# A change to a kernel

A Trainium2 kernel in Tile. Each change is traced through the code before it is run; then its result is given, and at the end why.

## The inputs

From the reference program:

~~~python
kernel_name = 'mk_adaln_attn_ffn_d2_seqx_r4_682ef0'
~~~

The reference program's inputs, by name, type and shape:

~~~text
x: float32 [2, 1024, 256]
cond_8: float32 [2, 8]
L0_cond_weight: float32 [8, 256, 256]
L0_cond_mask: float32 [256, 256]
L0_cond_bias: float32 [256]
L0_attn_wq: float32 [2, 256, 128]
L0_attn_wk: float32 [2, 256, 128]
L0_attn_wv: float32 [2, 256, 128]
L0_attn_wo: float32 [256, 256]
L0_cond2_W_up: float32 [8, 512, 256]
L0_cond2_b_up: float32 [8, 512]
L0_cond2_W_gate: float32 [8, 512, 256]
L0_cond2_b_gate: float32 [8, 512]
L0_cond2_W_down: float32 [8, 256, 512]
L0_cond2_b_down: float32 [8, 256]
L0_ffn_Wg: float32 [8, 256]
L0_ffn_W1: float32 [8, 256, 1024]
L0_ffn_W2: float32 [8, 512, 256]
L1_cond_skill_gate: float32 [8, 256, 1024]
L1_cond_skill_up: float32 [8, 256, 1024]
L1_cond_skill_down: float32 [8, 1024, 256]
L1_cond_shared_gate: float32 [256, 1024]
L1_cond_shared_up: float32 [256, 1024]
L1_cond_shared_down: float32 [1024, 256]
L1_attn_Wg: float32 [256, 256]
L1_attn_bg: float32 [256]
L1_attn_Wc: float32 [256, 256]
L1_attn_bc: float32 [256]
L1_cond2_W_base: float32 [256, 256]
L1_cond2_b_base: float32 [256]
L1_cond2_As: float32 [8, 16, 256]
L1_cond2_Bs: float32 [8, 256, 16]
L1_ffn_W1: float32 [1024, 256]
L1_ffn_b1: float32 [1024]
L1_ffn_W2: float32 [256, 1024]
L1_ffn_b2: float32 [256]
~~~

## The kernel

This version passes the check below.

~~~python
from contextlib import ExitStack
import numpy as np
import concourse.bass as bass
import concourse.tile as tile
from concourse import mybir
from concourse.masks import make_identity
F32 = mybir.dt.float32
F16 = mybir.dt.float16
BF = mybir.dt.bfloat16
U32 = mybir.dt.uint32
AF = mybir.ActivationFunctionType
ALU = mybir.AluOpType
AX = mybir.AxisListType
PSUM = bass.MemoryType.PSUM
DRAM = bass.MemoryType.DRAM
P = 128
NT = 2048
TC = 4
CW = 512
E = 8
CAP = 640
NSC = 9216
def body(tc, A, out, dbg=None):
    nc = tc.nc
    act, dve, pool, pe = nc.scalar, nc.vector, nc.gpsimd, nc.tensor
    def opn(name, **kw):
        es = ExitStack()
        return es, es.enter_context(tc.tile_pool(name=name, bufs=1, reuse_waits="tile", **kw))
    s_cp, cp = opn("cp", side="left")
    s_wp, wp = opn("wp", side="left")
    s_dp = ExitStack()
    dp = s_dp.enter_context(tc.tile_pool(name="dp", bufs=1, space=DRAM))
    s_pt, pt = opn("pt", space=PSUM)
    s_ps, pss = opn("pss", space=PSUM)
    s_b0, lb0 = opn("lb0", side="left")
    s_b1, lb1 = opn("lb1", side="left")
    lb = (lb0, lb1)
    s_a1, la1 = opn("la1", side="right")
    s_a2, la2 = opn("la2", side="right")
    def dump(name, ap):
        if dbg is not None and name in dbg:
            nc.sync.dma_start(dbg[name], ap)
    PT = [pt, 3]
    def psum(name, shape=(P, CW), dt=F32):
        return PT[0].tile(list(shape), dt, tag="t", name=name, bufs=PT[1])
    def mm3(ps, terms, start=True, stop=True):
        n = len(terms)
        for i, (wh, wl, ah, al) in enumerate(terms):
            pe.matmul(ps, lhsT=wh, rhs=ah, start=start and i == 0, stop=False)
            pe.matmul(ps, lhsT=wl, rhs=ah, start=False, stop=False)
        for i, (wh, wl, ah, al) in enumerate(terms):
            pe.matmul(ps, lhsT=wh, rhs=al, start=False, stop=stop and i == n - 1)
    def raw_tile(name):
        return wp.tile([P, 1024], F32, tag="raw", name=name, bufs=4)
    def pair_tile(p, tag, name, bufs):
        return p.tile([P, 2, 2, CW], F16, tag=tag, name=name, bufs=bufs)
    def split_w(hi, lo, src, scale, eng=None):
        if eng is pool:
            pool.tensor_scalar_mul(src, src, scale)
            act.copy(hi, src)
            pool.tensor_tensor(lo, src, hi, ALU.subtract)
            return
        act.activation(hi, src, AF.Copy, scale=scale)
        dve.scalar_tensor_tensor(lo, src, scale, hi, ALU.mult, ALU.subtract)
    def split_ps(dst, m, ps, bias=None, scale=1.0, cols=slice(0, CW)):
        hi, lo = dst[:, m, 0, cols], dst[:, m, 1, cols]
        if bias is not None:
            act.activation(hi, ps, AF.Identity, bias=bias)
            dve.scalar_tensor_tensor(lo, ps, bias, hi, ALU.add, ALU.subtract)
        else:
            act.activation(hi, ps, AF.Copy, scale=scale)
            dve.scalar_tensor_tensor(lo, ps, scale, hi, ALU.mult, ALU.subtract)
    def split_sb(dst, m, src, eng=None, cols=slice(0, CW)):
        act.copy(dst[:, m, 0, cols], src)
        (eng or dve).tensor_tensor(dst[:, m, 1, cols], src, dst[:, m, 0, cols], ALU.subtract)
    fl = lambda a: a.rearrange("p k o -> p (k o)")
    condbc = cp.tile([P, 2, E], F32, name="condbc")
    nc.sync.dma_start(fl(condbc), A["cond"].rearrange("b g -> (b g)").partition_broadcast(P))
    xres = []
    for t in range(TC):
        x_t = cp.tile([P, 2, CW], F32, name=f"xres{t}")
        xres.append(x_t)
    wraw = []
    for g2 in range(4):
        r = raw_tile(f"wc{g2}")
        for i in range(2):
            nc.sync.dma_start(
                r[:, i * 512:(i + 1) * 512], A["wc"][:, g2 * 1024 + i * 512:g2 * 1024 + (i + 1) * 512])
        wraw.append(r)
    qr0 = la1.tile([P, 1024], F32, tag="pf", name="qr0", bufs=2)
    qr1 = la1.tile([P, 1024], F32, tag="pf", name="qr1", bufs=2)
    nc.sync.dma_start(qr0[:, 0:512], A["wqkvm"][:, 0:512])
    for m in range(2):
        nc.sync.dma_start(xres[0][:, m], A["xT"][:, m, 0:CW])
    pb = cp.tile([P, 18], F32, name="pb")
    nc.sync.dma_start(pb, A["pb"])
    nc.sync.dma_start(qr0[:, 512:1024], A["wqkvm"][:, 512:1024])
    nc.sync.dma_start(qr1, A["wqkvm"][:, 1024:2048])
    rope = la2.tile([P, 3, 8, 32], F32, name="rope")
    nc.sync.dma_start(rope.rearrange("p a t i -> p (a t i)"), A["rope"])
    for t in range(1, TC):
        nc.sync.dma_start(xres[t], A["xT"][:, :, t * CW:(t + 1) * CW])
    ident = cp.tile([P, P], F32, name="ident")
    make_identity(nc, ident)
    identb = cp.tile([P, P], BF, name="identb")
    pool.tensor_copy(identb, ident)
    cmask = cp.tile([P, P], BF, name="cmask")
    pool.memset(cmask, 0.0)
    pool.affine_select(out=cmask, in_=cmask, pattern=[[-1, P]], compare_op=ALU.is_ge,
                       fill=-1e30, base=0, channel_multiplier=1)
    tri = cp.tile([P, P], BF, name="tri")
    pool.memset(tri, 1.0)
    pool.affine_select(out=tri, in_=tri, pattern=[[1, P]], compare_op=ALU.is_gt,
                       fill=0.0, base=0, channel_multiplier=-1)
    c64 = cp.tile([64, P], F16, name="c64")
    pool.memset(c64, 64.0)
    onesb = cp.tile([P, P], BF, name="onesb")
    pool.memset(onesb, 1.0)
    zero = cp.tile([P, 256], F16, name="zero")
    pool.memset(zero, 0.0)
    xe = dp.tile([NSC, 512], F16, name="xe")
    eo = dp.tile([E * CAP, 256], F32, name="eo")
    zrow = xe[0:E * CAP].rearrange("(e p n) (g f) -> e p (n g) f", e=E, p=P, g=2)
    def zero_init(e):
        nc.sync.dma_start(zrow[e], zero.unsqueeze(1).to_broadcast([P, 2 * CAP // P, 256]))
    wb = []
    wt0 = la1.tile([P, 1024], F32, tag="ph", name="wt0", bufs=3)
    wt1 = la1.tile([P, 1024], F32, tag="ph", name="wt1", bufs=3)
    def w_bot(b):
        h = la2.tile([P, 2, 256], F16, name=f"wbh{b}")
        l = la2.tile([P, 2, 256], F16, name=f"wbl{b}")
        for k in range(2):
            acc = wt0[:, b * 512 + k * 256:b * 512 + (k + 1) * 256]
            for g in range(E):
                src = wraw[g // 2][:, (g % 2) * 512 + k * 256:(g % 2) * 512 + (k + 1) * 256]
                y = condbc[:, b, g:g + 1]
                if b == 0 and (k == 0 or g > 4):
                    if g == 0:
                        dve.tensor_scalar(acc, src, y, None, ALU.mult)
                    else:
                        dve.scalar_tensor_tensor(acc, src, y, acc, ALU.mult, ALU.add)
                elif g == 0:
                    act.activation(acc, src, AF.Copy, scale=y)
                else:
                    tmp = wt1[:, (g % 4) * 256:(g % 4 + 1) * 256]
                    act.activation(tmp, src, AF.Copy, scale=y)
                    pool.tensor_tensor(acc, acc, tmp, ALU.add)
        for k in range(2):
            acc = wt0[:, b * 512 + k * 256:b * 512 + (k + 1) * 256]
            dve.scalar_tensor_tensor(acc, acc, 32.0, qr0[:, k * 256:(k + 1) * 256], ALU.mult, ALU.mult)
            act.copy(h[:, k], acc)
            dve.tensor_tensor(l[:, k], acc, h[:, k], ALU.subtract)
        wb.append((h, l))
    w_bot(0)
    bs = cp.tile([P, 18], F32, name="bs")
    act.mul(bs[:, 0:2], pb[:, 0:2], 32.0)
    act.mul(bs[:, 2:4], pb[:, 2:4], 0.5)
    act.mul(bs[:, 6:8], pb[:, 6:8], 64.0)
    wqh = la2.tile([P, 2, 768], F16, name="wqh")
    wql = la2.tile([P, 2, 768], F16, name="wql")
    split_w(wqh[:, 0, 0:512], wql[:, 0, 0:512], qr0[:, 512:1024], 16.0)
    split_w(wqh[:, 0, 512:768], wql[:, 0, 512:768], qr1[:, 0:256], 16.0)
    split_w(wqh[:, 1], wql[:, 1], qr1[:, 256:1024], 16.0)
    QK, VS, OS, PO, MX, LT = {}, {}, {}, {}, {}, [None]
    x1s = [None] * TC
    SQ = (0,3)
    LQ = []
    def qkv(t):
        b, j = t // 2, t % 2
        if j == 0:
            QK[b] = la1.tile([P, 4, 2, 1024], F16, tag="qk", name=f"qk{b}", bufs=2)
            VS[b] = la1.tile([P, 8, 2, 256], F16, tag="vs", name=f"vs{b}", bufs=2)
        xs = pair_tile(la2, "x0", f"x0s{t}", 1)
        for m in range(2):
            split_sb(xs, m, xres[t][:, m], dve if t == 0 else pool)
        hs = pair_tile(la2, "hs", f"hs{t}", 2)
        for mo in range(2):
            ps = psum(f"pc{t}{mo}")
            osl = slice(mo * P, (mo + 1) * P)
            h, l = wb[b]
            mm3(ps, [(h[:, k, osl], l[:, k, osl], xs[:, k, 0], xs[:, k, 1]) for k in range(2)])
            split_ps(hs, mo, ps, bias=bs[:, mo:mo + 1])
        dump(f"hs{t}", hs)
        vs = VS[b]
        for tb in range(4):
            kc = 4 * j + tb
            tsl = slice(tb * P, (tb + 1) * P)
            hp_ = [(hs[:, k, 0, tsl], hs[:, k, 1, tsl]) for k in range(2)]
            big = pss.tile([P, 1024], F32, tag="s", name=f"pa{t}{tb}", bufs=2) if t in SQ and tb % 2 else None
            ps = psum(f"pq{t}{tb}") if big is None else big[:, 0:CW]
            mm3(ps, [(*hp_[k], wqh[:, k, 0:512], wql[:, k, 0:512]) for k in range(2)])
            pv = ps.rearrange("p (h d) -> p h d", h=4)
            pr = pv[:, :, 0:64].rearrange("p h (e i) -> p h e i", e=2)
            ra = la2.tile([P, 4, 2, 32], F32, tag="ra", name="ra", bufs=2)
            rb = la2.tile([P, 4, 2, 32], F32, tag="rb", name="rb", bufs=2)
            cs_ = rope[:, 0, kc].unsqueeze(1).unsqueeze(1).to_broadcast([P, 4, 2, 32])
            sn_ = rope[:, 1:3, kc].unsqueeze(1).to_broadcast([P, 4, 2, 32])
            dve.tensor_tensor(ra, pr, cs_, ALU.mult)
            dve.tensor_tensor(rb, pr[:, :, ::-1, :], sn_, ALU.mult)
            lp_ = pool.tensor_tensor(ra, ra, rb, ALU.add)
            qh = la2.tile([P, 4, 2, P], F16, tag="qh", name="qh", bufs=2)
            rv = ra.rearrange("p h e i -> p h (e i)")
            act.copy(qh[:, :, 0, 0:64], rv)
            pool.tensor_tensor(qh[:, :, 1, 0:64], rv, qh[:, :, 0, 0:64], ALU.subtract)
            act.activation(qh[:, :, 0, 64:128], pv[:, :, 64:128], AF.Copy, scale=1.0 / 64)
            dve.scalar_tensor_tensor(qh[:, :, 1, 64:128], pv[:, :, 64:128], 1.0 / 64, qh[:, :, 0, 64:128], ALU.mult, ALU.subtract)
            tr = nc.sync.dma_start_transpose(QK[b].rearrange("p a l t -> p (a l) t")[:, :, kc * P:(kc + 1) * P],
                                        qh.rearrange("p h l d -> p (h l d)"))
            LT[0] = tr = tr.ins
            if t < 2:
                with tc.issue_after(tr):
                    zero_init(4 * t + tb)
            ps = psum(f"pv{t}{tb}", (P, 256)) if big is None else big[:, CW:CW + 256]
            mm3(ps, [(*hp_[k], wqh[:, k, 512:768], wql[:, k, 512:768]) for k in range(2)])
            LQ[:] = [lp_.ins, act.activation(vs[:, kc, 0], ps, AF.Copy, scale=1.0 / 64).ins]
            dve.scalar_tensor_tensor(vs[:, kc, 1], ps, 1.0 / 64, vs[:, kc, 0], ALU.mult, ALU.subtract)
    SC = 1.0 / (64.0 * 128.0)
    LN256 = 5.545177444479562
    def att_scores(b, qt, heads):
        nk = (qt + 1) * P
        nh = len(heads)
        qsl = slice(qt * P, (qt + 1) * P)
        s = pss.tile([P, 1024], F32, tag="s", name=f"s{b}{qt}{heads[0]}", bufs=2)
        for i, hd in enumerate(heads):
            qs, ks = QK[b][:, hd], QK[b][:, 2 + hd]
            for c0 in range(0, nk, CW):
                c1 = min(nk, c0 + CW)
                last = c1 == nk
                o = s[:, i * CW + c0:i * CW + c1]
                pe.matmul(o, lhsT=qs[:, 0, qsl], rhs=ks[:, 0, c0:c1], start=True, stop=False)
                pe.matmul(o, lhsT=qs[:, 0, qsl], rhs=ks[:, 1, c0:c1], start=False, stop=False)
                pe.matmul(o, lhsT=qs[:, 1, qsl], rhs=ks[:, 0, c0:c1], start=False, stop=not last)
                if last:
                    pe.matmul(s[:, i * CW + nk - P:i * CW + nk], lhsT=identb, rhs=cmask, start=False, stop=True)
        if heads[0] == 0:
            MX[b, qt] = la1.tile([P, 4, 2], F32, tag="mx", name=f"mx{b}{qt}", bufs=4)
        mx = MX[b, qt]
        h0 = heads[0]
        if nh == 2:
            dve.tensor_reduce(mx[:, 0], s.rearrange("p (h n) -> p h n", h=2)[:, :, 0:nk], AX.X, ALU.max)
        else:
            dve.tensor_reduce(mx[:, 0, h0:h0 + 1], s[:, 0:nk], AX.X, ALU.max)
        dve.tensor_scalar(mx[:, 1, h0:h0 + nh], mx[:, 0, h0:h0 + nh], -SC, LN256, ALU.mult, ALU.add)
        pf = la1.tile([P, 1024], F32, tag="pf", name="pf", bufs=2)
        ph = la1.tile([P, 2048], F16, tag="ph", name="ph", bufs=3)
        phv = ph[:, 0:nh * 2 * nk].rearrange("p (h l n) -> p h l n", h=nh, l=2)
        pfv = pf[:, 0:nh * nk].rearrange("p (h n) -> p h n", h=nh)
        for i, hd in enumerate(heads):
            act.activation(pfv[:, i], s[:, i * CW:i * CW + nk], AF.Exp, bias=mx[:, 1, hd:hd + 1], scale=SC,
                           accum_out=mx[:, 2, hd:hd + 1])
        act.copy(phv[:, :, 0], pfv)
        half = 0 if nh * nk < 512 else (nk * 5 // 8 // 32 * 32 if nh == 1 else nk // 2)
        if half:
            dve.tensor_tensor(phv[:, :, 1, 0:half], pfv[:, :, 0:half], phv[:, :, 0, 0:half], ALU.subtract)
        pool.tensor_tensor(phv[:, :, 1, half:nk], pfv[:, :, half:nk], phv[:, :, 0, half:nk], ALU.subtract)
        pT = la1.tile([P, 16, P], F16, tag="pT", name="pT", bufs=3)
        nc.sync.dma_start_transpose(pT[:, 0:nh * 2 * (qt + 1)], ph[:, 0:nh * 2 * nk])
        return pT
    def att_out(b, qt, heads, pT):
        vs = VS[b]
        if (b, qt // 4) not in OS:
            OS[b, qt // 4] = pair_tile(la1, "os", f"os{b}{qt // 4}", 2)
        if heads[0] == 0:
            PO[b, qt] = pss.tile([P, 2, P], F32, tag="o", name=f"po{b}{qt}", bufs=1)
        po = PO[b, qt]
        n = qt + 1
        for i, hd in enumerate(heads):
            vsl = slice(hd * P, (hd + 1) * P)
            o = i * 2 * n
            mm3(po[:, hd], [(pT[:, o + kc], pT[:, o + n + kc], vs[:, kc, 0, vsl], vs[:, kc, 1, vsl]) for kc in range(n)])
        if heads[-1] == 1:
            mx = MX[b, qt]
            dve.reciprocal(mx[:, 3], mx[:, 2])
            on = la1.tile([P, 2, P], F32, tag="on", name=f"on{b}{qt}", bufs=1)
            oq = la1.tile([P, 2, 2, P], F16, tag="oq", name=f"oq{b}{qt}", bufs=2)
            dve.tensor_tensor(on, po, mx[:, 3].unsqueeze(2).to_broadcast([P, 2, P]), ALU.mult)
            act.copy(oq[:, :, 0], on)
            dve.tensor_tensor(oq[:, :, 1], on, oq[:, :, 0], ALU.subtract)
            dst = OS[b, qt // 4].rearrange("p h l q -> p (h l) q")[:, :, (qt % 4) * P:(qt % 4 + 1) * P]
            nc.sync.dma_start_transpose(dst, oq.rearrange("p h l q -> p (h l q)"))
    def att_proj(b, j, cols):
        t = 2 * b + j
        os_ = OS[b, j]
        if x1s[t] is None:
            x1s[t] = pair_tile(lb[b], "x1", f"x1s{t}", 2)
        for mo in range(2):
            ps = pss.tile([P, CW], F32, tag="o", name=f"pw{t}{mo}{cols.start}", bufs=1)[:, cols]
            osl = slice(mo * P, (mo + 1) * P)
            mm3(ps, [(woh[:, k, osl], wol[:, k, osl], os_[:, k, 0, cols], os_[:, k, 1, cols]) for k in range(2)])
            xr = xres[t][:, mo, cols]
            dve.scalar_tensor_tensor(xr, ps, 1.0 / 128, xr, ALU.mult, ALU.add)
            split_sb(x1s[t], mo, xr, cols=cols)
        if cols.stop == CW:
            dump(f"x1_{t}", xres[t])
    def attention(b, order, lag=2):
        seq = []
        for qt in order:
            seq += [(qt, (0, 1))] if qt < 4 else [(qt, (0,)), (qt, (1,))]
        pts = {}
        for i in range(len(seq) + lag):
            if i < len(seq):
                pts[i] = att_scores(b, *seq[i])
            if i >= lag:
                qt, heads = seq[i - lag]
                att_out(b, qt, heads, pts.pop(i - lag))
                if heads[-1] == 1:
                    j, r4 = qt // 4, qt % 4
                    if (b, j) == (1, 1):
                        if r4 % 2:
                            att_proj(b, j, slice((r4 - 1) * P, (r4 + 1) * P))
                    elif r4 == 3:
                        att_proj(b, j, slice(0, CW))
    qkv(0)
    lq0 = LQ[:]
    w_bot(1)
    qkv(1)
    r = raw_tile("rwo")
    woh = la1.tile([P, 2, 256], F16, name="woh")
    wol = la1.tile([P, 2, 256], F16, name="wol")
    with tc.issue_after(LT[0]):
        nc.sync.dma_start(r[:, 0:512], A["wo"])
    split_w(fl(woh), fl(wol), r[:, 0:512], 16.0)
    lt1 = LT[0]
    attention(0, range(8))
    qkv(2)
    qkv(3)
    s_a2.close()
    s_c2, hp = opn("hp", side="left")
    WgT = cp.tile([P, 2, E], F32, name="WgT")
    nc.sync.dma_start(WgT, A["WgT"])
    iota8 = cp.tile([P, E], F32, name="iota8")
    nc.sync.dma_start(iota8, A["iota8"].partition_broadcast(P))
    trash = cp.tile([P, 2, 16], F32, name="trash")
    nc.sync.dma_start(trash, A["trash"])
    gidx = cp.tile([P, 2, 16], U32, name="gidx")
    gates = cp.tile([P, 2, 16], F32, name="gates")
    cum = cp.tile([P, 17, E], BF, name="cum")
    dve.memset(cum[:, 0], 0.0)
    scat = []
    c2w = {}
    CE = (dve,pool)
    def c2_weights(b):
        lp = lb[b]
        r = nc.sync.value_load(cix[0:1, b, 0:1], min_val=0, max_val=7)
        bpk = lp.tile([P, 266], F32, name=f"bpk{b}")
        nc.sync.dma_start(bpk, A["bpk"][bass.ds(r, 1)].rearrange("o p f -> p (o f)"))
        wsp = lp.tile([P, 4096], F16, name=f"c2w{b}")
        wdn_hi = lp.tile([P, 4, 264], F16, name=f"wdnh{b}")
        wdn_lo = lp.tile([P, 4, 264], F16, name=f"wdnl{b}")
        for c in range(4):
            rw = raw_tile(f"c2r{b}{c}")
            nc.sync.dma_start(rw, A["c2"][bass.ds(r, 1), :, c * 1024:(c + 1) * 1024].rearrange("o p f -> p (o f)"))
            if c < 2:
                split_w(wsp[:, c * 2048:c * 2048 + 1024], wsp[:, c * 2048 + 1024:(c + 1) * 2048], rw, 64.0, CE[b])
            elif c == 2:
                split_w(wdn_hi[:, :, 0:256], wdn_lo[:, :, 0:256], rw.rearrange("p (k o) -> p k o", k=4), 64.0, CE[b])
            else:
                pm = psum(f"pm{b}", (P, 4, E))
                for hc in range(4):
                    for k in range(2):
                        pe.matmul(pm[:, hc], lhsT=rw[:, k * 512 + hc * P:k * 512 + (hc + 1) * P], rhs=WgT[:, k],
                                  start=k == 0, stop=k == 1)
                split_w(wdn_hi[:, :, 256:264], wdn_lo[:, :, 256:264], pm, 64.0)
        bdx = raw_tile(f"bdx{b}")
        brow = bdx[:, 512:776]
        dve.tensor_scalar_mul(brow[:, 0:256], bpk[:, 10:266], 64.0)
        bdk = bdx[:, 0:256].rearrange("p (k m) -> p k m", k=2)
        dve.tensor_copy(bdk, bpk[:, 8:10].unsqueeze(2).to_broadcast([P, 2, P]))
        pl = psum(f"pl{b}", (P, E))
        for k in range(2):
            pe.matmul(pl, lhsT=bdk[:, k], rhs=WgT[:, k], start=k == 0, stop=k == 1)
        dve.tensor_scalar_mul(brow[:, 256:264], pl, 64.0)
        bw = lp.tile([64, 264], F16, name=f"bw{b}")
        dve.memset(bw, 0.0)
        act.copy(bw[0:1], brow[0:1])
        act.copy(bw[32:33], brow[32:33])
        dve.tensor_tensor(bw[32:33], brow[32:33], bw[32:33], ALU.subtract)
        bx = lp.tile([P, 12], F32, name=f"bx{b}")
        dve.tensor_scalar_mul(bx[:, 0:8], bpk[:, 0:8], 64.0)
        dve.tensor_scalar_mul(bx[:, 8:12], bpk[:, 0:4], 0.5)
        c2w[b] = (wsp, wdn_hi, wdn_lo, bw, bx)
    def route(t, b0, nb, zt, lg, ps):
        jb = 4 * t + b0
        jsl = slice(jb, jb + nb)
        rp = (hp, hp, cp)[t] if t < 3 else lw
        lm = rp.tile([P, nb, E], F32, tag=f"lm{max(t, 1)}", name=f"lm{jb}", bufs=2)
        li = hp.tile([P, nb, E], U32, tag="li", name="li", bufs=2)
        for i in range(nb):
            dve.max(lm[:, i], lg[b0 + i])
            dve.max_index(li[:, i], lm[:, i], lg[b0 + i])
        lf = rp.tile([P, 2, nb], F32, tag=f"lf{max(t, 1)}", name=f"lf{jb}", bufs=2)
        dve.tensor_copy(lf, li[:, :, 0:2].rearrange("p t k -> p k t"))
        oh = hp.tile([P, 2, nb, E], F32, tag="oh", name="oh", bufs=2)
        dve.tensor_tensor(oh, iota8.unsqueeze(1).unsqueeze(1).to_broadcast([P, 2, nb, E]),
                          lf.unsqueeze(3).to_broadcast([P, 2, nb, E]), ALU.is_equal)
        sel = hp.tile([P, nb, E], BF, tag="sel", name="sel", bufs=2)
        dve.tensor_tensor(sel, oh[:, 0], oh[:, 1], ALU.add)
        pp = ps[:, 264:264 + nb * E].rearrange("p (t e) -> p t e", e=E)
        pe.matmul(pp, lhsT=onesb, rhs=cum[:, jb].unsqueeze(1).to_broadcast([P, nb, E]), start=True, stop=False)
        pe.matmul(pp, lhsT=tri, rhs=sel, start=False, stop=nb == 1)
        for i in range(nb - 1):
            pe.matmul(pp[:, i + 1:nb], lhsT=onesb, rhs=sel[:, i].unsqueeze(1).to_broadcast([P, nb - 1 - i, E]),
                      start=False, stop=i == nb - 2)
        for i in range(nb):
            dve.tensor_tensor(cum[:, jb + i + 1], cum[:, jb + i], sel[:, i], ALU.add)
        base = hp.tile([P, 2, nb], F32, tag="base", name="base", bufs=2)
        dve.tensor_scalar_mul(base, lf, float(CAP))
        dve.tensor_tensor(oh, oh, pp.unsqueeze(1).to_broadcast([P, 2, nb, E]), ALU.mult)
        pos = rp.tile([P, 2, nb], F32, tag=f"pos{max(t, 1)}", name=f"pos{jb}", bufs=2)
        dve.tensor_reduce(pos, oh, AX.X, ALU.add)
        ia = hp.tile([P, 2, nb], F32, tag="ia", name="ia", bufs=2)
        ib = hp.tile([P, 2, nb], F32, tag="ib", name="ib", bufs=2)
        dve.scalar_tensor_tensor(ib, pos, float(CAP) - 0.5, trash[:, :, jsl], ALU.is_gt, ALU.mult)
        dve.scalar_tensor_tensor(ia, pos, float(CAP), base, ALU.min, ALU.add)
        sidx = rp.tile([P, 2, nb], U32, tag=f"sidx{max(t, 1)}", name=f"sidx{jb}", bufs=2)
        RT[:] = [dve.tensor_tensor(sidx, ia, ib, ALU.max).ins]
        for i in range(nb):
            for k in range(2):
                ins = pool.indirect_dma_start(out=xe, out_offset=bass.IndirectOffsetOnAxis(ap=sidx[:, k, i:i + 1], axis=0),
                                              in_=zt[b0 + i].rearrange("p a d -> p (a d)"), in_offset=None)
                for q in scat:
                    tc.declare_no_dep(ins.ins, q.ins, reason="disjoint rows")
                scat.append(ins)
        def rest():
            rq = hp if t < 2 else lw
            keep = rq.tile([P, 2, nb], F32, tag=f"keep{t // 2}", name="keep", bufs=2)
            dve.tensor_scalar(keep, pos, float(CAP) - 0.5, None, ALU.is_lt)
            dve.tensor_scalar(pos, pos, float(CAP - 1), None, ALU.min)
            gi = rq.tile([P, 2, nb], F32, tag=f"gi{t // 2}", name="gi", bufs=2)
            dve.tensor_scalar(gi, lf, -384.0, 3584.0, ALU.mult, ALU.add)
            dve.scalar_tensor_tensor(gi, pos, 511.5, gi, ALU.is_gt, ALU.mult)
            dve.scalar_tensor_tensor(pos, lf, 512.0, pos, ALU.mult, ALU.add)
            dve.tensor_tensor(gidx[:, :, jsl], gi, pos, ALU.add)
            gd = rq.tile([P, 2, nb], F32, tag=f"gd{t // 2}", name="gd", bufs=2)
            dve.tensor_tensor(gd[:, 1], lm[:, :, 1], lm[:, :, 0], ALU.subtract)
            act.activation(gd[:, 1], gd[:, 1], AF.Exp, scale=1.0 / 4096)
            dve.tensor_scalar_add(gd[:, 0], gd[:, 1], 1.0)
            dve.reciprocal(gd[:, 0], gd[:, 0])
            dve.tensor_tensor(gd[:, 1], gd[:, 1], gd[:, 0], ALU.mult)
            dve.tensor_tensor(gates[:, :, jsl], gd, keep, ALU.mult)
        return rest
    mw = {}
    mx3 = []
    def moe_weights(e):
        if e % 6 < 2:
            if not mx3:
                mx3.extend(lw.tile([P, 2, 2, 1024], F16, tag=f"ex0{i}", name=f"mx{i}") for i in range(3))
            w2 = mx3[2 * (e % 6)]
            chunks = [w2[:, 0], w2[:, 1], mx3[1][:, e % 6]]
        else:
            wsp = mp.tile([P, 3, 2, 1024], F16, tag="ws", name=f"mw{e}", bufs=4)
            chunks = [wsp[:, c] for c in range(3)]
        mw[e] = chunks
        raws = []
        def load(c):
            rw = raw_tile(f"mr{e}{c}")
            nc.sync.dma_start(rw, A["moe"][e, :, c * 1024:(c + 1) * 1024])
            raws.append(rw)
        def split(c):
            split_w(chunks[c][:, 0], chunks[c][:, 1], raws[c], 64.0)
        for c in range(3):
            load(c)
        return split
    cmx = cp.tile([P, 2, E], F32, name="cmx")
    cix = cp.tile([P, 2, E], U32, name="cix")
    rwx = cp.tile([P, 2, E], F32, name="rwx")
    rsum = cp.tile([P, 2, 1], F32, name="rsum")
    rmx = cp.tile([P, 2, E], F32, name="rmx")
    rix = cp.tile([P, 2, E], U32, name="rix")
    wsum = cp.tile([P, 2, 1], F32, name="wsum")
    we = cp.tile([P, 2, 2], F32, name="we")
    wex = cp.tile([P, 2, 2], F32, name="wex")
    for b in range(2):
        dve.max(cmx[:, b], condbc[:, b])
        dve.max_index(cix[:, b], cmx[:, b], condbc[:, b])
    dve.tensor_tensor(rwx, condbc, cmx[:, :, 0:1].to_broadcast([P, 2, E]), ALU.subtract)
    act.activation(rwx, rwx, AF.Exp)
    dve.tensor_reduce(rsum, rwx, AX.X, ALU.add)
    dve.reciprocal(rsum, rsum)
    dve.tensor_tensor(rwx, rwx, rsum.to_broadcast([P, 2, E]), ALU.mult)
    for b in range(2):
        dve.max(rmx[:, b], rwx[:, b])
        dve.max_index(rix[:, b], rmx[:, b], rwx[:, b])
    dve.tensor_reduce(wsum, rmx[:, :, 0:2], AX.X, ALU.add)
    dve.reciprocal(wsum, wsum)
    dve.tensor_tensor(we, rmx[:, :, 0:2], wsum.to_broadcast([P, 2, 2]), ALU.mult)
    dve.tensor_scalar_mul(wex, we, 1.0 / 12.0)
    dve.scalar_tensor_tensor(we, we, 1.0 - 1.0 / 12.0, wex, ALU.mult, ALU.add)
    dve.tensor_scalar_mul(we, we, 64.0)
    hids, PZ, RT, ZA = {}, [None], [], []
    def c2_up(t, cols=slice(0, CW)):
        wsp, _, _, _, bx = c2w[t // 2]
        n = cols.stop - cols.start
        if t not in hids:
            hids[t] = hp.tile([P, 4, 2, CW], F16, tag="hid", name=f"hid{t}", bufs=2)
        hid = hids[t]
        for hc in range(4):
            pu, pg = psum(f"pu{t}{hc}", (P, n)), psum(f"pg{t}{hc}", (P, n))
            for ps, base in ((pu, 0), (pg, 2048)):
                mm3(ps, [(wsp[:, base + k * 512 + hc * P:base + k * 512 + (hc + 1) * P],
                          wsp[:, base + 1024 + k * 512 + hc * P:base + 1024 + k * 512 + (hc + 1) * P],
                          x1s[t][:, k, 0, cols], x1s[t][:, k, 1, cols]) for k in range(2)])
            th = hp.tile([P, CW], F32, tag="silu", name="silu", bufs=2)[:, 0:n]
            us = hp.tile([P, CW], F32, tag="us", name="us", bufs=2)[:, 0:n]
            act.activation(th, pu, AF.Tanh, bias=bx[:, 8 + hc:9 + hc], scale=1.0 / 128)
            act.activation(us, pu, AF.Identity, bias=bx[:, hc:hc + 1])
            dve.scalar_tensor_tensor(th, th, 1.0, us, ALU.add, ALU.mult)
            dve.scalar_tensor_tensor(th, pg, bx[:, 4 + hc:5 + hc], th, ALU.add, ALU.mult)
            act.activation(hid[:, hc, 0, cols], th, AF.Copy, scale=1.0 / 128)
            dve.scalar_tensor_tensor(hid[:, hc, 1, cols], th, 1.0 / 128, hid[:, hc, 0, cols], ALU.mult, ALU.subtract)
    def c2_down(t, blocks):
        _, wdn_hi, wdn_lo, bw, _ = c2w[t // 2]
        hid = hids[t]
        if blocks[0] == 0:
            hids[t, "z"] = ({}, {})
        zt, lg = hids[t, "z"]
        nb = 1 if t < 2 else 2
        zp = hp if t < 3 else PZ[0]
        for tb in blocks[::2]:
            z = zp.tile([P, 2, 2, 256], F16, tag="zt", name=f"zt{t}{tb}", bufs=3)
            if t < 2:
                pss_ = [psum(f"pz{t}{tb + i}").unsqueeze(1) for i in range(2)]
            else:
                pss_ = [pss.tile([P, 2, CW], F32, tag="s", name=f"pz{t}{tb}", bufs=2)]
            for j, ps in enumerate(pss_):
                for i in range(nb):
                    tsl = slice((tb + j + i) * P, (tb + j + i + 1) * P)
                    pe.matmul(ps[:, i, 0:264], lhsT=c64, rhs=bw, start=True, stop=False)
                    mm3(ps[:, i, 0:264], [(hid[:, hc, 0, tsl], hid[:, hc, 1, tsl], wdn_hi[:, hc], wdn_lo[:, hc])
                                          for hc in range(4)], start=False)
                js = slice(j, j + nb)
                ZA[:] = [act.activation(z[:, js, 0], ps[:, :, 0:256], AF.Copy, scale=1.0 / 64).ins]
                dve.scalar_tensor_tensor(z[:, js, 1], ps[:, :, 0:256], 1.0 / 64, z[:, js, 0], ALU.mult, ALU.subtract)
                for i in range(nb):
                    zt[tb + j + i] = z[:, j + i]
                    lg[tb + j + i] = ps[:, i, 256:264]
        def go():
            with tc.high_priority():
                return route(t, blocks[0], len(blocks), zt, lg, ps[:, nb - 1])
        return go
    with tc.issue_after(lt1):
        c2_weights(0)
    attention(1, range(8))
    c2_up(0)
    c2_up(1)
    with tc.issue_after(LT[0]):
        c2_weights(1)
    c2_down(0, [0, 1, 2, 3])()()
    c2_down(1, [0, 1, 2, 3])()()
    c2_up(2)
    rests = [c2_down(2, [0, 1])(), c2_down(2, [2, 3])()]
    s_a1.close()
    s_zp, PZ[0] = opn("zp", side="left")
    s_lw, lw = opn("lw", side="right")
    s_xb, xb = opn("xb", side="right")
    split0 = moe_weights(0)
    lor = raw_tile("lor")
    nc.sync.dma_start(lor, A["lora"])
    c2_up(3, slice(0, 256))
    c2_up(3, slice(256, 512))
    rests.append(c2_down(3, [0, 1])())
    rests.append(c2_down(3, [2, 3])())
    with tc.issue_after(RT[0]), tc.issue_after(ZA[0]):
        for c in range(3):
            split0(c)
    s_ps.close()
    s_pt.close()
    s_pt, pt = opn("pt2", space=PSUM)
    PT[:] = [pt, 4]
    s_pa, pa = opn("pa", space=PSUM)
    s_zp.close()
    s_c2.close()
    s_b1.close()
    s_b0.close()
    def load_mlp(name, src, dscale, pl_, tag):
        ws = []
        for hf in range(3):
            w = pl_.tile([P, 2, 2, 1024], F16, tag=f"{tag}{hf}", name=f"{name}{hf}")
            ws.append(w)
            def go(hf=hf, w=w):
                for c in range(2):
                    rw = raw_tile(f"{name}r{hf}{c}")
                    nc.sync.dma_start(rw, src((2 * hf + c) * 1024))
                    sc_ = 64.0 if (hf < 2 or dscale is None) else dscale
                    split_w(w[:, c, 0], w[:, c, 1], rw, sc_)
            yield go
        return ws
    def start_mlp(*a):
        g = load_mlp(*a)
        gos = []
        while True:
            try:
                gos.append(next(g))
            except StopIteration as st:
                return st.value, gos
    def load_ex(b, k):
        r = nc.sync.value_load(rix[0:1, b, k:k + 1], min_val=0, max_val=7)
        return start_mlp(f"ex{b}{k}", lambda o: A["l1"][bass.ds(r, 1), :, o:o + 1024].rearrange("o p f -> p (o f)"),
                         we[:, b, k:k + 1], lw if k == 0 else gp, f"ex{k}")
    shared, todo = start_mlp("sh", lambda o: A["shw"][:, o:o + 1024], None, lw, "sh")
    wgc = {}
    weff = []
    tern = []
    def prep_gru():
        for nm in ("mWg", "mWc"):
            rw = raw_tile("r" + nm)
            nc.sync.dma_start(rw[:, 0:512], A[nm])
            h = lw.tile([P, 2, 256], F16, name=nm + "h")
            l = lw.tile([P, 2, 256], F16, name=nm + "l")
            split_w(fl(h), fl(l), rw[:, 0:512], 16.0)
            wgc[nm] = (h, l)
    def prep_lora():
        wrow = lw.tile([P, 2], F32, name="wrow")
        nc.sync.dma_start(wrow, A["condr"])
        for b in range(2):
            bw = lw.tile([P, 256], F32, tag="bw", name=f"bw{b}")
            dve.tensor_scalar(bw, lor[:, 256:512], wrow[:, b:b + 1], 2.0, ALU.mult, ALU.mult)
            ps = psum(f"plo{b}", (P, 2, 256))
            for k in range(2):
                pe.matmul(ps[:, k], lhsT=lor[:, k * P:(k + 1) * P], rhs=bw, start=True, stop=True)
            wf = raw_tile(f"wf{b}")
            dve.tensor_tensor(wf[:, 0:512], lor[:, 512:1024], fl(ps), ALU.add)
            h = lw.tile([P, 2, 256], F16, name=f"weh{b}")
            l = lw.tile([P, 2, 256], F16, name=f"wel{b}")
            split_w(fl(h), fl(l), wf[:, 0:512], 64.0)
            weff.append((h, l))
    ones = lw.tile([P, P], F32, name="ones")
    pool.memset(ones, 1.0)
    tst = {}
    def tern_sum(i):
        nm = ("fW1", "fW2")[i]
        tw = lw.tile([P, 2048], F16, name="t" + nm)
        st = lw.tile([P, 8], F32, name=f"st{i}")
        rws = []
        tst[i] = (tw, st, rws)
        for c in range(2):
            rw = raw_tile(f"rt{i}{c}")
            nc.sync.dma_start(rw, A[nm][:, c * 1024:(c + 1) * 1024])
            dve.tensor_reduce(st[:, c:c + 1], rw, AX.X, ALU.add, apply_absolute_value=True)
            rws.append(rw)
        dve.tensor_tensor(st[:, 2:3], st[:, 0:1], st[:, 1:2], ALU.add)
    def tern_round(i):
        tw, st, rws = tst[i]
        ps = psum(f"pst{i}", (P, 1))
        pe.matmul(ps, lhsT=ones, rhs=st[:, 2:3], start=True, stop=True)
        dve.tensor_scalar(st[:, 3:4], ps, 1.0 / 262144, 1e-8, ALU.mult, ALU.max)
        dve.tensor_scalar_mul(st[:, 4:5], st[:, 3:4], 0.5)
        dve.tensor_scalar_mul(st[:, 5:6], st[:, 3:4], -0.5)
        for c in range(2):
            tsl = slice(c * 1024, (c + 1) * 1024)
            dve.tensor_scalar(tw[:, tsl], rws[c], st[:, 5:6], None, ALU.is_lt)
            dve.scalar_tensor_tensor(tw[:, tsl], rws[c], st[:, 4:5], tw[:, tsl], ALU.is_gt, ALU.subtract)
        tern.append(tw)
    with tc.issue_after(RT[0]):
        prep_lora()
    todo = rests + todo[:2] + [prep_gru] + todo[2:] + [lambda: tern_sum(0), lambda: tern_round(0), lambda: tern_sum(1), lambda: tern_round(1)]
    s_mo, mp = opn("mo", side="left")
    NL = 5
    def moe_load(e, s0, n, tag):
        xt = mp.tile([P, 4, n], F16, tag="xt" + tag, name=f"xt{e}{tag}", bufs=2)
        rows = xe[e * CAP + s0:e * CAP + s0 + n]
        nc.sync.dma_start_transpose(xt, rows)
        return xt
    LD, LG = [], []
    def moe_run(e, xt, s0, n, tag, extra=None, mid=None):
        wsp = mw[e]
        hh = mp.tile([P, 4, 2, n], F16, tag="hh" + tag, name=f"hh{e}{tag}", bufs=2)
        for hc in range(4):
            pi, pg = psum(f"mi{e}{tag}{hc}", (P, n)), psum(f"mg{e}{tag}{hc}", (P, n))
            for ps, off in ((pi, hc * P), (pg, 512 + hc * P)):
                mm3(ps, [(wsp[k][:, 0, off:off + P], wsp[k][:, 1, off:off + P],
                          xt[:, k], xt[:, 2 + k]) for k in range(2)])
            g = mp.tile([P, n], F32, tag="mgel", name="mgel", bufs=3)
            ia_ = act.activation(g, pi, AF.Gelu, scale=1.0 / 4096)
            id_ = dve.tensor_tensor(g, g, pg, ALU.mult)
            LG[:] = [act.copy(hh[:, hc, 0], g).ins]
            LD[:] = [(pool if tag == "a" else dve).tensor_tensor(hh[:, hc, 1], g, hh[:, hc, 0], ALU.subtract).ins]
            if extra is not None and hc < 3:
                with tc.issue_after(ia_.ins), tc.issue_after(id_.ins):
                    extra(hc)
        if mid is not None:
            mid(0)
        for s5 in range(n // P):
            ps = pa.tile([P, 256], F32, tag="acc", name=f"me{e}{tag}{s5}", bufs=4)
            ssl = slice(s5 * P, (s5 + 1) * P)
            mm3(ps, [(hh[:, hc, 0, ssl], hh[:, hc, 1, ssl],
                      wsp[2][:, 0, hc * 256:(hc + 1) * 256],
                      wsp[2][:, 1, hc * 256:(hc + 1) * 256]) for hc in range(4)])
            eb = xb.tile([P, 256], F32, tag="eb", name=f"eb{e}{tag}{s5}", bufs=3)
            act.activation(eb, ps, AF.Copy, scale=2.0 ** -18)
            r0 = e * CW + s5 * P if tag == "a" else E * CW + e * P
            nc.sync.dma_start(eo[r0:r0 + P], eb)
    split1 = moe_weights(1)
    for c in range(3):
        split1(c)
    for e in range(E):
        sp = moe_weights(e + 2) if e + 2 < E else None
        if 0 < e < E - 2:
            for c in range(3):
                sp(c)
        xa = moe_load(e, 0, CW, "a")
        moe_run(e, xa, 0, CW, "a", sp if e == 0 else None)
        if e < E - NL:
            xb_ = moe_load(e, CW, P, "b")
            moe_run(e, xb_, CW, P, "b")
        if e == 0:
            with tc.issue_after(RT[0]), tc.issue_after(ZA[0]):
                for _ in range(4):
                    todo.pop(0)()
            dump("gates", gates)
            dump("gidx", gidx)
        else:
            for _ in range(2 if e < 4 else 1):
                if todo:
                    todo.pop(0)()
    x2s = {}
    cts = {}
    def gather(t):
        for tb in range(4):
            jb = 4 * t + tb
            gt = xb.tile([P, 2, 256], F32, tag="gt", name=f"gt{jb}", bufs=4)
            for k in range(2):
                pool.indirect_dma_start(out=gt[:, k], out_offset=None, in_=eo[0:E * CW] if t == 0 else eo,
                                        in_offset=bass.IndirectOffsetOnAxis(ap=gidx[:, k, jb:jb + 1], axis=0))
            cts[jb] = gt
    def weigh(jb):
        gt = cts[jb]
        dve.tensor_scalar(gt[:, 0], gt[:, 0], gates[:, 0, jb:jb + 1], None, ALU.mult)
        dve.scalar_tensor_tensor(gt[:, 0], gt[:, 1], gates[:, 1, jb:jb + 1], gt[:, 0], ALU.mult, ALU.add)
    def combine(t):
        xs = pair_tile(xb, "x2", f"x2s{t}", 2)
        for tb in range(4):
            jb = 4 * t + tb
            ct = cts.pop(jb)[:, 0]
            ps = psum(f"pt{jb}", (P, 2, P))
            for m in range(2):
                pe.transpose(ps[:, m], ct[:, m * P:(m + 1) * P], ident)
            bsl = slice(tb * P, (tb + 1) * P)
            dve.tensor_tensor(xres[t][:, :, bsl], xres[t][:, :, bsl], ps, ALU.add)
        for m in range(2):
            split_sb(xs, m, xres[t][:, m])
        x2s[t] = xs
        dump(f"x2_{t}", xres[t])
    for i, e in enumerate(range(E - NL, E)):
        if i == 1:
            gather(0)
        xb_ = moe_load(e, CW, P, "b")
        moe_run(e, xb_, CW, P, "b", mid=combine if i == NL - 1 else None)
        if NL - 3 <= i < NL - 1:
            with tc.issue_after(LD[0]):
                for jb in range(2):
                    weigh(2 * (i - NL + 3) + jb)
    with tc.issue_after(LG[0]):
        act.preload_act_table(AF.Gelu_apprx_tanh)
    while todo:
        todo.pop(0)()
    s_mo.close()
    s_gp, gp = opn("gp", side="left")
    LAG = 2
    def l1_steps(t, mlps):
        xs = x2s[t]
        st = {}
        seq = [(mi, hc) for mi in range(3) for hc in range(8)]
        def up(i):
            if i == 0:
                st["acc"] = [pa.tile([P, CW], F32, tag="acc", name=f"ac{t}{mo}", bufs=4) for mo in range(2)]
            mi, hc = seq[i]
            w = mlps[mi]
            fsl = slice(hc * P, (hc + 1) * P)
            pg, pu = psum(f"lg{t}{mi}{hc}"), psum(f"lu{t}{mi}{hc}")
            for ps, wi in ((pg, 0), (pu, 1)):
                mm3(ps, [(w[wi][:, k, 0, fsl], w[wi][:, k, 1, fsl], xs[:, k, 0], xs[:, k, 1]) for k in range(2)])
            g = gp.tile([P, CW], F32, tag="lgel", name="lgel", bufs=3)
            ia_ = act.activation(g, pg, AF.Gelu_apprx_tanh, scale=1.0 / 64)
            id_ = dve.tensor_tensor(g, g, pu, ALU.mult)
            GL[:] = [ia_.ins, id_.ins]
            hl = gp.tile([P, 2, CW], F16, tag="lhl", name="lhl", bufs=4)
            act.copy(hl[:, 0], g)
            dve.tensor_tensor(hl[:, 1], g, hl[:, 0], ALU.subtract)
            st[i] = hl
        def down(i):
            mi, hc = seq[i]
            w = mlps[mi][2]
            hl = st.pop(i)
            dsl = [slice((hc % 4) * 256 + mo * P, (hc % 4) * 256 + (mo + 1) * P) for mo in range(2)]
            n = len(seq)
            for mo in range(2):
                pe.matmul(st["acc"][mo], lhsT=w[:, hc // 4, 0, dsl[mo]], rhs=hl[:, 0], start=i == 0, stop=False)
                pe.matmul(st["acc"][mo], lhsT=w[:, hc // 4, 1, dsl[mo]], rhs=hl[:, 0], start=False, stop=False)
            for mo in range(2):
                pe.matmul(st["acc"][mo], lhsT=w[:, hc // 4, 0, dsl[mo]], rhs=hl[:, 1], start=False, stop=i == n - 1)
        def step(i):
            if i < len(seq):
                up(i)
            if i >= LAG:
                down(i - LAG)
        return [lambda i=i: step(i) for i in range(len(seq) + LAG)], st
    last = {}
    GL = []
    def gru(t, accs):
        cs = pair_tile(gp, "act", f"cs{t}", 5)
        for mo in range(2):
            split_ps(cs, mo, accs[mo], scale=1.0 / 64)
        dump(f"cs{t}", cs)
        x3 = pair_tile(gp, "act", f"x3s{t}", 5)
        lc = gp.tile([P, 2], F32, tag="lc", name=f"lc{t}", bufs=2)
        for mo in range(2):
            osl = slice(mo * P, (mo + 1) * P)
            pg, pc = psum(f"gg{t}{mo}"), psum(f"gc{t}{mo}")
            for ps, nm in ((pg, "mWg"), (pc, "mWc")):
                wh, wl = wgc[nm]
                mm3(ps, [(wh[:, k, osl], wl[:, k, osl], cs[:, k, 0], cs[:, k, 1]) for k in range(2)])
            ga = gp.tile([P, CW], F32, tag="ga", name="ga", bufs=2)
            ca = gp.tile([P, CW], F32, tag="ca", name="ca", bufs=2)
            act.activation(ga, pg, AF.Tanh, bias=bs[:, 2 + mo:3 + mo], scale=1.0 / 2048)
            act.activation(ca, pc, AF.Tanh, bias=pb[:, 4 + mo:5 + mo], scale=1.0 / 1024)
            dve.tensor_scalar(ga, ga, 0.5, 0.5, ALU.mult, ALU.add)
            init = 0.0 if t % 2 == 0 else last[t - 1][:, mo:mo + 1]
            hn = gp.tile([P, CW], F32, tag="hn", name="hn", bufs=2)
            dve.tensor_tensor_scan(hn, ga, ca, init, ALU.mult, ALU.add)
            if t % 2 == 0:
                dve.tensor_copy(lc[:, mo:mo + 1], hn[:, CW - 1:CW])
            dve.tensor_tensor(xres[t][:, mo], xres[t][:, mo], hn, ALU.add)
            split_sb(x3, mo, xres[t][:, mo])
        last[t] = lc
        dump(f"x3_{t}", xres[t])
        return x3
    def lora(t, x3):
        ys = pair_tile(gp, "act", f"ys{t}", 5)
        wh, wl = weff[t // 2]
        for mo in range(2):
            osl = slice(mo * P, (mo + 1) * P)
            ps = psum(f"py{t}{mo}")
            mm3(ps, [(wh[:, k, osl], wl[:, k, osl], x3[:, k, 0], x3[:, k, 1]) for k in range(2)])
            split_ps(ys, mo, ps, bias=bs[:, 6 + mo:7 + mo])
        dump(f"ys{t}", ys)
        return ys
    def ffn_steps(t, ys):
        tw1, tw2 = tern
        st = {}
        def step(i):
            if i == 0:
                st["acc"] = [pa.tile([P, CW], F32, tag="acc", name=f"af{t}{mo}", bufs=4) for mo in range(2)]
            accs = st["acc"]
            if i < 8:
                fc = i
                ps = psum(f"pf{t}{fc}")
                for hl_ in range(2):
                    for k in range(2):
                        pe.matmul(ps, lhsT=tw1[:, k * 1024 + fc * P:k * 1024 + (fc + 1) * P], rhs=ys[:, k, hl_],
                                  start=k == 0 and hl_ == 0, stop=k == 1 and hl_ == 1)
                g = gp.tile([P, CW], F32, tag="lgel", name="fgel", bufs=3)
                act.activation(g, ps, AF.Gelu, bias=pb[:, 8 + fc:9 + fc], scale=1.0 / 64)
                hl = gp.tile([P, 2, CW], F16, tag="lhl", name="fhl", bufs=4)
                act.copy(hl[:, 0], g)
                dve.tensor_tensor(hl[:, 1], g, hl[:, 0], ALU.subtract)
                st[fc] = hl
            if i >= LAG:
                fc = i - LAG
                hl = st.pop(fc)
                tail = t == TC - 1 and i == 7 + LAG
                for hl_, mo in ((0, 0), (1, 0), (0, 1), (1, 1)) if tail else ((0, 0), (0, 1), (1, 0), (1, 1)):
                    pe.matmul(accs[mo], lhsT=tw2[:, fc * 256 + mo * P:fc * 256 + (mo + 1) * P], rhs=hl[:, hl_],
                              start=fc == 0 and hl_ == 0, stop=fc == 7 and hl_ == 1)
            if i == 7 + LAG:
                for mo in range(2):
                    ot = gp.tile([P, CW], F32, tag="ot", name="ot", bufs=2)
                    n = 256 if tail and mo else CW
                    for c in range(0, CW, n):
                        dve.scalar_tensor_tensor(ot[:, c:c + n], accs[mo][:, c:c + n], pb[:, 16 + mo:17 + mo],
                                                 xres[t][:, mo, c:c + n], ALU.add, ALU.add)
                        nc.sync.dma_start(out[:, mo, t * CW + c:t * CW + c + n], ot[:, c:c + n])
        return [lambda i=i: step(i) for i in range(8 + LAG)]
    prev = None
    mlps = None
    for t in range(TC):
        b = t // 2
        if t % 2 == 0:
            e0, gos = load_ex(b, 0)
            if t > 0:
                for go in gos:
                    go()
                gos = []
            e1, gos1 = load_ex(b, 1)
            gos = gos + gos1
            mlps = [shared, e0, e1]
        steps, st = l1_steps(t, mlps)
        fsteps = None
        for i, s_ in enumerate(steps):
            s_()
            if t % 2 == 0 and gos and i in ((1, 2, 4, 6, 8, 11) if t == 0 else (3, 5, 8)):
                with tc.issue_after(GL[0]), tc.issue_after(GL[1]):
                    gos.pop(0)()
            if i == 2 and t < TC - 1:
                gather(t + 1)
                for jb in range(4):
                    weigh(4 * (t + 1) + jb)
            if prev is not None:
                if i == 1:
                    x3 = gru(prev[0], prev[1]["acc"])
                elif i == 4:
                    ys = lora(prev[0], x3)
                elif i == 7:
                    fsteps = ffn_steps(prev[0], ys)
                    if t < TC - 1:
                        for f_ in fsteps:
                            f_()
            if i == 14 and t < TC - 1:
                combine(t + 1)
        prev = (t, st)
    x3 = gru(prev[0], prev[1]["acc"])
    for f_ in fsteps[:6]:
        f_()
    ys = lora(prev[0], x3)
    for f_ in fsteps[6:] + ffn_steps(prev[0], ys):
        f_()
    for s_ in (s_gp, s_xb, s_lw, s_pa, s_pt, s_dp, s_wp, s_cp):
        s_.close()
def layout(inp):
    f = lambda n: np.asarray(inp[n])
    c = np.ascontiguousarray
    A = {}
    def kmaj(w, k):
        return w.reshape(k, P, -1).transpose(1, 0, 2).reshape(P, -1)
    A["xT"] = c(f("x").reshape(NT, 2, P).transpose(2, 1, 0))
    A["cond"] = c(f("cond_8"))
    A["condr"] = c(np.repeat(f("cond_8").T, 16, axis=0))
    A["wc"] = c(f("L0_cond_weight").reshape(E, 256, 2, P).transpose(3, 0, 2, 1).reshape(P, -1))
    mask = f("L0_cond_mask").reshape(256, 2, P).transpose(2, 1, 0).reshape(P, 512)
    wqkv = [f("L0_attn_" + n).transpose(1, 0, 2).reshape(2, P, 256) for n in ("wq", "wk", "wv")]
    wqkv = np.concatenate(wqkv, axis=2).transpose(1, 0, 2).reshape(P, 1536)
    A["wqkvm"] = c(np.concatenate([mask, wqkv], axis=1))
    A["wo"] = c(kmaj(f("L0_attn_wo"), 2))
    ang = np.power(np.float32(10000.0), -np.arange(32, dtype=np.int32) / np.float32(32)).astype(np.float32)
    rad = (np.arange(1024, dtype=np.float32)[:, None] * ang[None, :]).astype(np.float32)
    cos, sin = np.cos(rad).astype(np.float32), np.sin(rad).astype(np.float32)
    tab = np.stack([cos, -sin, sin]) / np.float32(64)
    A["rope"] = c(tab.reshape(3, 8, P, 32).transpose(2, 0, 1, 3).reshape(P, -1))
    def km(w, k):
        e = w.shape[0]
        return w.reshape(e, k, P, -1).transpose(0, 2, 1, 3).reshape(e, P, -1)
    up, gt, dn = f("L0_cond2_W_up"), f("L0_cond2_W_gate"), f("L0_cond2_W_down")
    A["c2"] = c(np.concatenate([km(up.transpose(0, 2, 1), 2), km(gt.transpose(0, 2, 1), 2),
                                km(dn.transpose(0, 2, 1), 4), km(dn, 2)], axis=2))
    bu, bg, bd = f("L0_cond2_b_up"), f("L0_cond2_b_gate"), f("L0_cond2_b_down")
    A["bpk"] = c(np.concatenate([bu.reshape(E, 4, P).transpose(0, 2, 1), bg.reshape(E, 4, P).transpose(0, 2, 1),
                                 bd.reshape(E, 2, P).transpose(0, 2, 1),
                                 np.broadcast_to(bd[:, None, :], (E, P, 256))], axis=2))
    A["WgT"] = c(f("L0_ffn_Wg").T.reshape(2, P, E).transpose(1, 0, 2))
    A["moe"] = c(np.concatenate([km(f("L0_ffn_W1"), 2), km(f("L0_ffn_W2"), 4)], axis=2))
    A["iota8"] = np.arange(8, dtype=np.float32)
    tok = np.arange(16)[None, :] * P + np.arange(P)[:, None]
    A["trash"] = c(np.stack([E * CAP + tok, E * CAP + NT + tok], axis=1).astype(np.float32))
    A["l1"] = c(np.concatenate([km(f("L1_cond_skill_gate"), 2), km(f("L1_cond_skill_up"), 2),
                                km(f("L1_cond_skill_down"), 8)], axis=2))
    A["shw"] = c(np.concatenate([kmaj(f("L1_cond_shared_gate"), 2), kmaj(f("L1_cond_shared_up"), 2),
                                 kmaj(f("L1_cond_shared_down"), 8)], axis=1))
    A["mWg"] = c(kmaj(f("L1_attn_Wg").T, 2))
    A["mWc"] = c(kmaj(f("L1_attn_Wc").T, 2))
    As, Bs = f("L1_cond2_As"), f("L1_cond2_Bs")
    A["lora"] = c(np.concatenate([As.reshape(P, 256), Bs.transpose(0, 2, 1).reshape(P, 256),
                                  kmaj(f("L1_cond2_W_base").T, 2)], axis=1))
    A["fW1"] = c(kmaj(f("L1_ffn_W1").T, 2))
    A["fW2"] = c(kmaj(f("L1_ffn_W2").T, 8))
    pp = lambda n, k: f(n).reshape(k, P).T
    A["pb"] = c(np.concatenate([pp("L0_cond_bias", 2), pp("L1_attn_bg", 2), pp("L1_attn_bc", 2),
                                pp("L1_cond2_b_base", 2), pp("L1_ffn_b1", 8), pp("L1_ffn_b2", 2)], axis=1))
    return A
def kernel(**inputs):
    import concourse.bacc as bacc
    from concourse.bass_utils import run_bass_kernel_spmd
    arrays = layout(inputs)
    nc = bacc.Bacc("TRN2", target_bir_lowering=False, num_devices=1)
    A = {k: nc.dram_tensor(k, v.shape, mybir.dt.from_np(v.dtype), kind="ExternalInput").ap() for k, v in arrays.items()}
    out = nc.dram_tensor("out", (P, 2, NT), F32, kind="ExternalOutput").ap()
    with tile.TileContext(nc, schedule_with_timeline_sim=True) as tc:
        body(tc, A, out)
    r = run_bass_kernel_spmd(nc, [arrays], core_ids=[0])
    o = np.asarray(r.results[0]["out"])
    return np.ascontiguousarray(o.transpose(2, 1, 0).reshape(2, 1024, 256))
~~~

## The check

Each version is built for the chip and then run in the instruction-level simulator with its race detector on. The run must end, and the outputs must be finite and agree with the reference within bounds. A version can fail by a data race, a semaphore race, a deadlock, NaN or inf, wrong values, a read of memory that it has not written, or a refusal by the build. The simulator fills memory that was never written with NaN and refuses most reads of bytes that still belong to an earlier tile. Tile gives a tile its slot at its first write; tiles of one tag take their slots in the order in which the code first writes them, while other ready work may be reordered; a deadlock over slots is found when the kernel is built. The race detector takes semaphore waits and drains, with what follows from them, as order. Queue order serves between TensorE's matmuls and transposes, except in the row-tile case below; on another engine it does not order a compute instruction's write after an earlier compute instruction's read, whatever the distance. It also counts as data races, when nothing orders them, two engines on one PSUM bank and 32-partition quadrant, reads included; two matmuls from different row tiles of one tiling mode into one bank and quadrant; and two Pool instructions in which different Q7 cores both read or both write the same 16 partitions, the cores being counted from each operand's start partition. A wait on an engine's compute instruction covers its earlier compute instructions. Most reads of SBUF or PSUM bytes last written under another tensor's name are refused, padding included.

## Change 1, to the kernel above

~~~diff
--- before.py
+++ after.py
@@ -514,14 +514,14 @@
         if blocks[0] == 0:
             hids[t, "z"] = ({}, {})
         zt, lg = hids[t, "z"]
-        nb = 1 if t < 2 else 2
+        nb = 1 if t < 2 else len(blocks)
         zp = hp if t < 3 else PZ[0]
         for tb in blocks[::2]:
             z = zp.tile([P, 2, 2, 256], F16, tag="zt", name=f"zt{t}{tb}", bufs=3)
             if t < 2:
                 pss_ = [psum(f"pz{t}{tb + i}").unsqueeze(1) for i in range(2)]
             else:
-                pss_ = [pss.tile([P, 2, CW], F32, tag="s", name=f"pz{t}{tb}", bufs=2)]
+                pss_ = [pss.tile([P, 2, CW], F32, tag="s", name=f"pz{t}{tb}", bufs=2)[:, 0:nb]]
             for j, ps in enumerate(pss_):
                 for i in range(nb):
                     tsl = slice((tb + j + i) * P, (tb + j + i + 1) * P)
@@ -559,7 +559,8 @@
     c2_up(3, slice(0, 256))
     c2_up(3, slice(256, 512))
     rests.append(c2_down(3, [0, 1])())
-    rests.append(c2_down(3, [2, 3])())
+    rests.append(c2_down(3, [2])())
+    rests.append(c2_down(3, [3])())
     with tc.issue_after(RT[0]), tc.issue_after(ZA[0]):
         for c in range(3):
             split0(c)
~~~

### Trace

1. The hunks in order.
 - `nb = 1 if t < 2 else len(blocks)`: the per-tile block count in `c2_down`; it sizes the loops, `js` and `ps[:, nb - 1]`.
 - `[:, 0:nb]` on the `pss` tile (tag "s", bufs=2): shortens the PSUM view used by the evacuation.
 - `c2_down(3, [2, 3])` becomes `c2_down(3, [2])` and `c2_down(3, [3])`. There are three `route` calls for t=3 instead of two, so one more first write on tags "s", "zt", "lm3", "lf3", "pos3", "sidx3", and one more entry in `rests`.

2. `nb` by call. For t=2, [0,1] and [2,3] both give 2, as before. For t=3, [0,1] gives 2 and [2], [3] give 1. For t<2 it stays 1. `blocks[::2]` is [2], then [3]. With nb=1, `j=0`, `i=0`, tsl is 256:384, then 384:512. `zt[2]`, `lg[2]`, `zt[3]`, `lg[3]` are each set before `route` reads them, and `hids[3, "z"]` was made by the [0,1] call. The indices close.

3. Shapes at nb=1: `ps` is [P,1,512], `ps[:, :, 0:256]` is [P,1,256], and `z[:, 0:1, 0]` is [P,1,256]. Without the slice, `ps[:, :, 0:256]` would be [P,2,256] against the [P,1,256] of `z[:, 0:1, 0]`; `[:, 0:nb]` closes that. Half of `z` stays unwritten, but the scatter reads only `zt[b0 + i]`, which is `z[:, 0]`.

4. `route(3, 2, 1, ...)` has jb=14 and `route(3, 3, 1, ...)` has jb=15. The `tri` matmul has `stop=nb == 1`, so True. The `range(nb - 1)` loop is empty. `cum[:, 15]` and then `cum[:, 16]` are written; there are 17 entries. The values agree with the two-block form, since `cum` carries the sum. `pp` sits at columns 264:272 of the bank. The first matmul there has `start=True`, and the Trainium skill says that clears bits and not data, so the logits at 256:264 survive. Closed.

5. Slots of "s" (2) and "zt" (3): the third "s" tile waits for pz30, read by the z evacuation and by `route`(12), all emitted earlier with no later reader. Three "zt" tiles fit three slots. Closed.

6. Slots of "lm3": `lm = rp.tile([P, nb, E], F32, tag=f"lm{max(t, 1)}", name=f"lm{jb}", bufs=2)`. For t=3 the pool is `lw`, and the tiles are lm12, lm14, lm15 on 2 slots. The first write of lm15, `dve.max(lm[:, i], lg[b0 + i])`, needs lm12 or lm14 released. Who reads lm12 and lm14 last? The `rest` of each does: `dve.tensor_tensor(gd[:, 1], lm[:, :, 1], lm[:, :, 0], ALU.subtract)`. The same holds for "lf3" (`gi` and `pos` in `rest` read `lf`) and "pos3". "sidx3" is read only by the scatters and is free of this.

7. Could the scheduler lift the `rest` of jb=12 or jb=14 ahead of the lm15 write? Ready work may be reordered, so the constraints on those `rest`s decide. `todo = rests + ...` with `rests` = [t2 jb8, t2 jb10, jb12, jb14, jb15]. At e == 0:
 `with tc.issue_after(RT[0]), tc.issue_after(ZA[0]):`
 `for _ in range(4): todo.pop(0)()`
 The four pops are jb8, jb10, jb12 and jb14, so the `rest`s of jb12 and jb14 run inside this block. `RT[:] = [dve.tensor_tensor(sidx, ia, ib, ALU.max).ins]` was last set by `route(3, 3, ...)`, hence it is the sidx15 instruction on DVE. Every DVE instruction of the `rest`s of jb12 and jb14 gets an edge behind sidx15.

8. Does sidx15 depend on lm15? `dve.max(lm15)` feeds `max_index` to `li`, then `lf`, `oh`, `sel`/`pp`, `pos`, `ia`/`ib` and `sidx`. It does. The chain is: lm15 first write waits for release of lm12 or lm14; that waits for the jb12 or jb14 `rest` subtract on DVE; both are held behind sidx15; that needs lm15. This is a cycle. In the old form t=3 had lm12 and lm14 only, exactly two slots, so no slot was waited for.

9. Is there an escape? High priority on `route` changes ranking, not edges. The jb12 and jb14 `rest`s are popped nowhere else. Tag "lm3" in `lw` is used only by t=3, since t=2 draws from `cp` under "lm2". No escape appears.

10. Remaining places: the "keep1", "gi1" and "gd1" tiles are consumed within each `rest`, so two slots rotate. The fifth `rest` (jb15) moves to e == 1, well before the gathers of t=3 read `gidx` and `weigh` reads `gates`. `load_mlp` work shifts one pop later; nothing there stops the build sooner.

11. The single fault is the slot cycle on "lm3" (with "lf3" and "pos3" alike). It holds on every schedule because both the slot wait and the ordering edge are fixed. The forecast is a deadlock found while the kernel is built, before any simulation.

Verdict before the run: it deadlocks (chance of passing: 4 in 100).

### Result

The version deadlocked.

~~~text
DeadlockException: Deadlock detected!
Tile lm15_3062 (needed by I-3064, InstMax from kernel.py::389) is waiting for a slot of tag 'lm3' of pool 'lw' (bufs=2); all of that tag's slots are held by lm12_2958, lm14_3015.
If the tiles on a line above must be live at the same time, raise bufs= for their tag or give some of them another tag.
  line 977, in kernel: with tile.TileContext(nc, schedule_with_timeline_sim=True) as tc:
~~~

## Trying a fix

Step 6 of the trace finds the fault, and steps 7 and 8 close the cycle: lm15_3062, written by InstMax I-3064, wants a slot of 'lm3' in 'lw' while lm12_2958 and lm14_3015 hold both. "lf3" and "pos3" are short likewise. Each needs a third slot for t=3.

~~~diff
--- before.py
+++ after.py
@@ -384,10 +384,11 @@
         jsl = slice(jb, jb + nb)
         rp = (hp, hp, cp)[t] if t < 3 else lw
-        lm = rp.tile([P, nb, E], F32, tag=f"lm{max(t, 1)}", name=f"lm{jb}", bufs=2)
+        rb_ = 3 if t == 3 else 2
+        lm = rp.tile([P, nb, E], F32, tag=f"lm{max(t, 1)}", name=f"lm{jb}", bufs=rb_)
         li = hp.tile([P, nb, E], U32, tag="li", name="li", bufs=2)
         for i in range(nb):
             dve.max(lm[:, i], lg[b0 + i])
             dve.max_index(li[:, i], lm[:, i], lg[b0 + i])
-        lf = rp.tile([P, 2, nb], F32, tag=f"lf{max(t, 1)}", name=f"lf{jb}", bufs=2)
+        lf = rp.tile([P, 2, nb], F32, tag=f"lf{max(t, 1)}", name=f"lf{jb}", bufs=rb_)
         dve.tensor_copy(lf, li[:, :, 0:2].rearrange("p t k -> p k t"))
         oh = hp.tile([P, 2, nb, E], F32, tag="oh", name="oh", bufs=2)
@@ -407,5 +408,5 @@
         dve.tensor_scalar_mul(base, lf, float(CAP))
         dve.tensor_tensor(oh, oh, pp.unsqueeze(1).to_broadcast([P, 2, nb, E]), ALU.mult)
-        pos = rp.tile([P, 2, nb], F32, tag=f"pos{max(t, 1)}", name=f"pos{jb}", bufs=2)
+        pos = rp.tile([P, 2, nb], F32, tag=f"pos{max(t, 1)}", name=f"pos{jb}", bufs=rb_)
         dve.tensor_reduce(pos, oh, AX.X, ALU.add)
         ia = hp.tile([P, 2, nb], F32, tag="ia", name="ia", bufs=2)
~~~

Three tiles on three slots leave the route of block 15 with no wait for the rest of block 12. The "sidx3" tag can keep two, because only scatters read it and none is held behind sidx15. The added slots take about 128 bytes per partition in lw, against a few KiB of estimated headroom. The remaining risk is the later place of the weight work in todo, which shifts by one pop and changes how raw slots rotate. Chance of passing: 88 in 100.

The patched version passed the check.

The pass confirms that three slots each for "lm3", "lf3" and "pos3" let the build and the simulated run end; the three slot counts were not tested apart, and the patched version was not run on a chip. The patch cures the fault for the check, keeps the whole change and costs a little space. The forecast's "none is held behind sidx15" is too wide: the scatters of block 15 read sidx15, while those of block 12 do not wait for it.

## Why change 1 failed

A tag has `bufs` slots, and a tile keeps its slot until its last use, here a reader. When all slots of the tag are held and `issue_after` holds their readers behind an instruction that needs the next tile of the tag, the wait can never end. The slot rule is Tile's, and the edge is in the code. Before the change, t=3 made two tiles of each such tag for two slots, so the late `rest` blocked no first write.

On a chip. The build stops while the instructions are being ordered, so no program exists and nothing reaches a chip.

The trace in hindsight. Steps 6 to 8 decided it, and they hold: three tiles on two slots, the late read in `rest`, and the edge behind sidx15. The result settles the doubt of step 9 for "lm3". That "lf3" and "pos3" would fail alike, as step 11 has it, follows from the code; no run left them at two slots with "lm3" mended. The shift of the weight work by one pop, in step 10, did no harm in the patched version.

To carry over. When a change adds a call that makes one more tile of a tag, count the tiles live until their last, deferred reader against `bufs`, and check whether an `issue_after` edge holds that reader behind the newest tile's own chain.
